# A change to a kernel

A Trainium2 kernel in raw Bass. Each change is traced through the code before it is run; then its result is given, and at the end why.

## The inputs

From the reference program:

~~~python
kernel_name = 'mk_recurrent_d2_jaxref_r8_d9c046'
~~~

The reference program's inputs, by name, type and shape:

~~~text
L0_attn_x: float32 [4, 1024, 128]
L0_attn_Wq: float32 [128, 128]
L0_attn_bq: float32 [128]
L0_attn_Wk: float32 [128, 128]
L0_attn_bk: float32 [128]
L0_attn_Wv: float32 [128, 128]
L0_attn_bv: float32 [128]
L0_attn_Wo: float32 [128, 128]
L0_attn_bo: float32 [128]
L0_attn_rel_table: float32 [255, 8]
L0_ffn_gate_w: float32 [128, 8]
L0_ffn_gate_b: float32 [8]
L0_ffn_expert_w: float32 [8, 128, 128]
L0_ffn_expert_b: float32 [8, 128]
L1_attn_Wq: float32 [128, 128]
L1_attn_Wk: float32 [128, 128]
L1_attn_Wv: float32 [128, 128]
L1_attn_Wo: float32 [128, 128]
L1_attn_lq1: float32 [8]
L1_attn_lk1: float32 [8]
L1_attn_lq2: float32 [8]
L1_attn_lk2: float32 [8]
L1_ffn_router_w: float32 [8, 128]
L1_ffn_w1: float32 [8, 256, 128]
L1_ffn_b1: float32 [8, 256]
L1_ffn_w2: float32 [8, 128, 256]
L1_ffn_b2: float32 [8, 128]
~~~

## The kernel

This version passes the check below. Parts that the changes do not touch are left out, as marked.

~~~python
# ... lines 1 to 5 stand in the diff
BF16 = mybir.dt.bfloat16
ALU = mybir.AluOpType
ACT = mybir.ActivationFunctionType
AX = mybir.AxisListType
P = 128
B, S, D = 4, 1024, 128
T = B * S
GROUP = 512
GT = GROUP // P
GROUPS = T // GROUP
H = 16
DH = 8
PAIRS = H // 2
NB = S // P
SLOTS = 6
QPART = [0, 0, 0, 1, 1, 2]
KPART = [0, 1, 2, 0, 1, 0]
ROWS = SLOTS * DH
KD = 2 * ROWS
KM = KD + 3
MAXLEN = 128
CH = 4
HALF = P // 2
CQ = HALF // CH
Y0 = P + HALF - 1
YW = Y0 + 2 * P
E = 8
FF = 256
LAMBDA_INIT = 0.8 - 0.6 * float(np.exp(-0.3 * 6))
EPS = 1e-5
SCALE = float(DH) ** -0.5
BIG = 1e30
# ... lines 38 to 92 stand in the diff
        def sb(name, shape, dt=F32):
            return ctx.enter_context(nc.sbuf_tensor(name, shape, dt))
        def sem(name):
            return ctx.enter_context(nc.semaphore(name))
        def dram(name, shape, dt=F32):
            return nc.dram_tensor(name, shape, dt, kind="Internal").ap()
        bank = ctx.enter_context(nc.psum_tensor("bank", [P, 8, 512], F32))
        eye = sb("eye", [P, P])
        eye_b = sb("eye_b", [P, P], BF16)
        mask_f = sb("mask_f", [P, 2, P])
# ... lines 103 to 118 stand in the diff
        lam_s = sb("lam_s", [P, 4])
        w = {}
        for n in ("q", "k", "v", "o"):
# ... lines 122 to 132 stand in the diff
        QP = sb("QP", [KD, QR, H, P], BF16)
        VV = sb("VV", [P, 2, NB, 168])
        newton = sb("newton", [P, 8])
        x_mid = dram("x_mid", (T, D))
        g_dram = dram("g_dram", (T, D))
        qk_dram = dram("qk_dram", (3, B, 3, D, S), BF16)
# ... lines 139 to 154 stand in the diff
            @block.sync
            def _(sp):
                for dst, src in loads:
                    sp.dma_start(dst, src).then_inc(weights_in, 16)
            @block.gpsimd
            def _(pool):
                pool.memset(QS[:, :, :, :, :], 0.0)
# ... lines 162 to 167 stand in the diff
                pool.drain()
            @block.vector
            def _(dve):
# ... lines 171 to 186 left out
                dve.tensor_reduce(lam_s[:, 0:2], lam_w[:, :, :], AX.X, ALU.add).then_inc(lam_sum, 1)
# ... lines 188 to 190 left out
                dve.tensor_scalar(lam_s[:, 3:4], lam_s[:, 2:3], -LAMBDA_INIT, None, ALU.add).then_inc(setup_done, 1)
            @block.scalar
# ... lines 193 to 198 stand in the diff
            t = newton[:, 0:n]
# ... lines 200 to 206 stand in the diff
                dve.tensor_tensor(t, t, v, ALU.mult)
                dve.drain()
                dve.scalar_tensor_tensor(y, t, 1.5, y, ALU.add, ALU.mult)
            dve.drain()
        def token_stage(layer, x_src, stage):
            n = f"t{layer}_"
            streams = 3 if layer == 0 else 2
            def local(name, shape, dt=F32):
                return stage.enter_context(nc.sbuf_tensor(f"{n}{name}", shape, dt))
# ... lines 216 to 238 left out
            x_in, x_free = sem(n + "x_in"), sem(n + "x_free")
            xn_ready, xt_psum, xt_ready = sem(n + "xn_ready"), sem(n + "xt_psum"), sem(n + "xt_ready")
            proj_psum, proj_used = sem(n + "proj_psum"), sem(n + "proj_used")
            f_ready, p1_ready, r_ready, p2_ready = (sem(n + s) for s in ("f_ready", "p1_ready", "r_ready", "p2_ready"))
            parts_ready, v_ready, qk_stored, v_stored = (sem(n + s) for s in ("parts_ready", "v_ready", "qk_stored", "v_stored"))
            logits_psum, c_ready, ct_psum, ct_ready, bias_psum, bias_used = (
                sem(n + s) for s in ("logits_psum", "c_ready", "ct_psum", "ct_ready", "bias_psum", "bias_used"))
            diff_ready, odds_ready = sem(n + "diff_ready"), sem(n + "odds_ready")
# ... lines 247 to 252 stand in the diff
            g_v = g_dram.rearrange("(g t p) d -> g p t d", t=GT, p=P)
            v_v = v_dram[layer].rearrange("(g t p) d -> g p t d", t=GT, p=P)
# ... lines 255 to 270 left out
            with nc.Block() as block:
                @block.gpsimd
                def _(pool):
# ... lines 274 to 288 left out
                def _(sp):
                    def store_v(f):
                        sp.wait_ge(v_ready, f + 1)
                        sp.dma_start(v_v[f], vw[:, :, :, :].rearrange("p t h d -> p t (h d)")).then_inc(v_stored, 16)
                    def store_qk(b, c):
                        f, span = 2 * b + c, slice(c * GROUP, (c + 1) * GROUP)
                        sp.wait_ge(parts_ready, f + 1)
                        for s in range(streams):
                            sp.dma_start(qk_dram[s][b][:, :, span].rearrange("r f s -> f r s"), PARTS[:, :, s, :]).then_inc(qk_stored, 16)
# ... lines 298 to 303 stand in the diff
                    with sp.Fori(1, B) as b:
                        for c in range(2):
# ... lines 306 to 310 left out
                    sp.wait_ge(v_stored, 16 * GROUPS + 1)
                    sp.wait_ge(qk_stored, 16 * streams * GROUPS + 1)
                    sp.wait_ge(g_stored, 16 * GROUPS + 1)
                @block.scalar
                def _(act):
                    if layer == 0:
# ... lines 317 to 322 stand in the diff
                                               bias=b1[:, k, h:h + 1]).then_inc(hid_ready, 1)
                        if kind == "gate":
                            act.wait_ge(acc_ready, f + 1)
                            act.activation(GE[:, :, :], ACC[:, p, :, :], ACT.Exp, scale=-1.0).then_inc(ge_ready, 1)
                        if kind == "front" and k == 1:
                            act.wait_ge(xt_psum, f + 1)
                            act.activation(XT[:, p, :], bank[:, SMALL, :], ACT.Copy).then_inc(xt_ready, 1)
# ... lines 330 to 344 left out
                def _(pe):
# ... lines 346 to 350 left out
                    def hidden(g, p, e):
                        for h in range(2):
                            pe.wait_ge(hid_ready, g * 2 * E + 2 * e + h + 1)
                            pe.matmul(bank[:, HB + h, :], w1[:, e, h * P:(h + 1) * P], XT[:, p, :],
# ... lines 355 to 360 stand in the diff
                                if k + 1 < E:
                                    hidden(f, p, k + 1)
                                elif not (type(f) is int and f == GROUPS - 1):
                                    hidden(f + 1, 1 - p, 0)
                                pe.wait_ge(hid_ready, f * 2 * E + 2 * k + 2 + 2)
                            pe.wait_ge(y_used, f * E + k + 1)
# ... lines 367 to 409 left out
                def _(dve):
# ... lines 411 to 447 left out
                    def take_projections(f):
                        for s in range(streams):
                            dve.wait_ge(proj_psum, 3 * f + min(s, 1) + 1)
                            src = bank[:, QB + min(s, 1), :]
# ... lines 452 to 502 left out
                    def body(kind, f, p, k):
# ... lines 504 to 529 left out
                        if kind == "front" and k == 7:
                            dve.wait_ge(bias_psum, f + 1)
                            dve.tensor_copy(ACC[:, p, :, :], bank[:, SMALL, :].rearrange("p (t d) -> p t d", t=GT))\
# ... lines 533 to 544 stand in the diff
            MR = local("MR", [H, P])
            OS = local("OS", [P, 512])
            RC = local("RC", [P, H])
# ... lines 548 to 554 left out
            XG = local("XG", [P, 2, 2, P])
            TM = local("TM", [P, P])
            XO = local("XO", [P, 2, P])
            kv_in = [sem(n + f"kv_in{i}") for i in range(2)]
            q_in = [sem(n + f"q_in{i}") for i in range(QR)]
            m_in = [sem(n + f"m_in{i}") for i in range(QR)]
# ... lines 561 to 567 stand in the diff
            xg_in = [sem(n + f"xg_in{i}") for i in range(2)]
            final_done = sem(n + "final_done")
            stored = [sem(n + f"stored{i}") for i in range(2)]
            VD = DH * (1 + layer)
            VH = H if layer == 0 else PAIRS
            KVD = 16 * (2 * SLOTS * (2 - layer) + 1)
            QRUNS = [(0, 3, 0), (3, 2, 1), (5, 1, 2)]
            QD = 16 * SLOTS * (4 if layer == 0 else 2)
            RING = [len(range(i, UNITS, QR)) for i in range(QR)]
            PAIRS_OF_BATCHES = B // 2
            x_v = x_src.rearrange("(c u p) d -> c u p d", u=UNITS, p=P)
            g_v = g_dram.rearrange("(c u p) d -> c u p d", u=UNITS, p=P)
            d_v = dst.rearrange("(c u p) d -> c u p d", u=UNITS, p=P)
            v_v = v_dram[layer].rearrange("(c b j p) d -> c b p j d", b=2, j=NB, p=P)
            qk_v = qk_dram.rearrange("s (c b) r (h d) i -> s c b r h d i", b=2, d=DH)
# ... lines 583 to 592 stand in the diff
                view = dst_bank.rearrange("p (h a q) -> p h a q", h=H, a=2)
                for pair in range(PAIRS):
                    qs = QS[0:rows, q, pair, :, :].rearrange("k h (a i) -> k h a i", a=2)[:, :, :, c * CQ:(c + 1) * CQ]
# ... lines 596 to 608 stand in the diff
                                     QS[0:rows, u % QR, pair, :, :].rearrange("k h i -> k (h i)"),
                                     start=k == 0, stop=not masked, skip_group_check=True)
                if masked:
                    last = pe.matmul(dst_bank.rearrange("p (h i) -> p h i", h=4), eye_b[:, :],
                                     mask_b[:, 1:2, :].broadcast_to([P, 4, P]), start=False, stop=True,
                                     skip_group_check=True)
                return last
            with nc.Block() as block:
# ... lines 617 to 624 stand in the diff
                                for hh in range(2):
                                    row = hh * ROWS + s * DH
                                    sp.dma_start(QS[row:row + DH, r, :, hh, :], src[hh][:, :, i0:i0 + P]).then_inc(q_in[r], 16)
                                if layer == 0:
                                    for a in range(2):
                                        row = a * ROWS + s * DH
                                        i1 = i0 + a * HALF
                                        sp.dma_start(QP[row:row + DH, r, :, a * HALF:(a + 1) * HALF],
                                                     qk_v[0, c, u // NB, part].rearrange("h d i -> d h i")[:, :, i1:i1 + HALF])\
                                          .then_inc(q_in[r], 16)
                    def load_kv(c, lb):
                        sp.wait_ge(o_copied, c * UNITS + NB * lb + AHEAD - NB)
                        for v in range(2 - layer):
                            for s in range(SLOTS):
                                for hh in range(2):
                                    row = hh * ROWS + s * DH
                                    src = qk_v[1 + v, c, lb, KPART[s]].rearrange("(p h) d i -> h d p i", h=2)[hh]
                                    sp.dma_start(KS[row:row + DH, lb, v, :, :], src).then_inc(kv_in[lb], 16)
                        sp.dma_start(VV[:, lb, :, 0:VH * (VD + 1)], v_v[c][lb]).then_inc(kv_in[lb], 16)
                    with sp.Fori(0, PAIRS_OF_BATCHES) as c:
                        load_q(c, 0)
                        load_kv(c, 0)
# ... lines 647 to 693 stand in the diff
                    with pe.Fori(0, PAIRS_OF_BATCHES) as c:
                        misc = [0]
                        seen = None
                        def misc_bank():
# ... lines 698 to 721 stand in the diff
                                                     KS[0:KD, u // NB, 0, h // 2, j0:j1], start=k == 0,
                                                     stop=not diagonal, skip_group_check=True)
                                if diagonal:
                                    out_m = mb[:, 0:heads * width].rearrange("p (h j) -> p h j", h=heads)
                                    last = pe.matmul(out_m[:, :, width - P:width], eye_b[:, :],
                                                     mask_b[:, 0:1, :].broadcast_to([P, heads, P]),
                                                     start=False, stop=True, skip_group_check=True)
                                last.then_inc(max_psum, 1)
# ... lines 730 to 769 stand in the diff
                                for k in range(4):
                                    last = pe.transpose(bank[:, MISC, k * P:(k + 1) * P], OS[:, k * P:(k + 1) * P], eye[:, :])
                                last.then_inc(ob_psum, 1)
                            elif kind == "oturn":
                                misc_bank()
                                pe.wait_ge(o_normed, c * UNITS + u + 1)
                                pe.transpose(bank[:, MISC, 0:P], OF[:, :], eye[:, :]).then_inc(ot_psum, 1)
                            elif kind == "oproj":
                                pe.wait_ge(ot_ready, c * UNITS + u + 1)
                                last = pe.matmul(bank[:, MISC, P:2 * P], OT[:, :], w["o", layer][:, :],
                                                 start=True, stop=layer == 1)
                                if layer == 0:
                                    last = pe.matmul(bank[:, MISC, P:2 * P], ones_row[:, :], bo[:, :], start=False, stop=True)
                                last.then_inc(s_psum, 1)
# ... lines 784 to 790 stand in the diff
                    dve.sem_inc(final_done, 2)
# ... lines 792 to 838 stand in the diff
                                        dve.drain()
                                    dve.sem_inc(m_ready, 1)
                            elif kind == "msplit":
                                mp = MP[:, u % 2, :, :]
                                mt = bank[0:H, MISC, 0:P]
                                dve.wait_ge(m_psum, c * UNITS + u + 1)
# ... lines 845 to 895 left out
        for layer, (src, dst) in enumerate(((xf, x_mid), (x_mid, out))):
# ... lines 897 to 900 left out
def kernel(L0_attn_x, L0_attn_Wq, L0_attn_bq, L0_attn_Wk, L0_attn_bk, L0_attn_Wv, L0_attn_bv, L0_attn_Wo, L0_attn_bo,
# ... lines 902 to 935 left out
    ins = {k[3:]: nc.dram_tensor(k, v.shape, mybir.dt.from_np(v.dtype), kind="ExternalInput").ap()
# ... lines 937 to 941 left out
~~~

## The check

Each version is built for the chip and then run in the instruction-level simulator with its race detector on. The run must end, and the outputs must be finite and agree with the reference within bounds. A version can fail by a data race, a semaphore race, a deadlock, NaN or inf, wrong values, a read of memory that it has not written, or a refusal by the build. The simulator fills memory that was never written with NaN and refuses most reads of bytes that still belong to an earlier tile. The race detector takes semaphore waits and drains, with what follows from them, as order. Queue order serves between TensorE's matmuls and transposes, except in the row-tile case below; on another engine it does not order a compute instruction's write after an earlier compute instruction's read, whatever the distance. It also counts as data races, when nothing orders them, two engines on one PSUM bank and 32-partition quadrant, reads included; two matmuls from different row tiles of one tiling mode into one bank and quadrant; and two Pool instructions in which different Q7 cores both read or both write the same 16 partitions, the cores being counted from each operand's start partition. A wait on an engine's compute instruction covers its earlier compute instructions. Most reads of SBUF or PSUM bytes last written under another tensor's name are refused, padding included.

## Change 1, to the kernel above

~~~diff
--- before.py
+++ after.py
@@ -1,5 +1,6 @@
 import concourse.bass as bass
 from concourse import mybir
+from collections import namedtuple
 from contextlib import ExitStack
 import numpy as np
 F32 = mybir.dt.float32
@@ -38,55 +39,107 @@
 CLAMP = 1e18
 UNITS = 2 * NB
 MR_, XR = 3, 3
-ER = 3
+ER = 2
 QR = 3
 AHEAD = 2 * NB
 def position_table_rows(rel):
     y = np.arange(YW)
     out = [rel[np.clip(HALF * a + MAXLEN - 1 - (y - Y0), 0, 2 * MAXLEN - 2)].T for a in range(2) for _ in range(SLOTS)]
     return np.concatenate(out, 0)
+Step = namedtuple("Step", "kind u jb part n need first last", defaults=(None,) * 6)
+def block_order(layer, u):
+    k = u % NB
+    return k if layer == 0 else (NB - 1 - k // 2 if k % 2 == 0 else k // 2)
+def is_near(layer, ib, jb):
+    return layer == 0 and abs(ib - jb) <= 1
 def attention_plan(layer):
-    plan = []
-    nmax = nexp = njb = 0
+    raw = []
     for s in range(UNITS + 2):
         items = []
         if s < UNITS:
-            ib, m = s % NB, []
+            ib, m = block_order(layer, s), []
             if layer == 0:
-                m += [("max", s, jb, c) for jb in range(NB) for c in range(CH)]
-                m += [("maxt", s, None, c) for c in range(H // 4)]
+                nears = [jb for jb in range(NB) if is_near(layer, ib, jb)]
+                fars = [jb for jb in range(NB) if not is_near(layer, ib, jb)]
+                for k, jb in enumerate(fars):
+                    m += [Step("max", s, jb, c, first=k == 0) for c in range(CH)]
+                    if 0 < k <= len(nears):
+                        m += [Step("nmax", s, nears[k - 1], c) for c in range(CH)]
+                    if k < len(nears):
+                        m += [Step("near", s, nears[k], c) for c in range(CH)]
+                m[-1] = m[-1]._replace(last=True)
+                m += [Step("maxt", s, None, c) for c in range(H // 4)]
             else:
                 if ib >= 4:
-                    m += [("max", s, 0, (h, 1)) for h in range(H)]
+                    m += [Step("max", s, 0, (h, 1)) for h in range(H)]
                 heads = max(1, 4 // (ib % 4 + 1))
-                m += [("max", s, ib // 4, (h, heads)) for h in range(0, H, heads)]
+                m += [Step("max", s, ib // 4, (h, heads)) for h in range(0, H, heads)]
+            weight = {"near": 1.5, "nmax": 0.4}
+            total, at = sum(weight.get(it.kind, 1.0) for it in m), 0.0
+            for it in m:
+                at += weight.get(it.kind, 1.0)
+                items.append((at / total * 0.82, it))
+            items.append((0.86, Step("mrow", s)))
+            items.append((0.87, Step("msplit", s)))
+        if 1 <= s <= UNITS:
+            u = s - 1
+            ib = block_order(layer, u)
+            jbs = [jb for jb in range(NB if layer == 0 else ib + 1) if not is_near(layer, ib, jb)]
+            nears = [jb for jb in range(NB) if is_near(layer, ib, jb)]
+            m = []
+            for k, jb in enumerate(jbs):
+                for c in range(CH):
+                    m.append(Step("exp", u, jb, c))
+                    if k:
+                        m.append(Step("av", u, jbs[k - 1], c, first=k == 1, last=k == len(jbs) and not nears))
+            m += [Step("av", u, jbs[-1], c, first=len(jbs) == 1, last=not nears) for c in range(CH)]
+            begin, end = (0.1, 0.6) if layer == 0 else (0.0, 1.0)
             for k, it in enumerate(m):
-                items.append(((k + 0.5) / len(m) * 0.8, it + (nmax,)))
-                nmax += 1
-            items.append((0.85, ("mrow", s)))
-            items.append((0.86, ("msplit", s)))
-        if 1 <= s <= UNITS:
-            u, m = s - 1, []
-            jbs = NB if layer == 0 else u % NB + 1
-            for jb in range(jbs):
-                for c in range(CH):
-                    m.append(("exp", u, jb, c, nexp, njb + jb))
-                    nexp += 1
-                    if jb:
-                        m.append(("av", u, jb - 1, c, njb + jb - 1, jbs))
-            m += [("av", u, jbs - 1, c, njb + jbs - 1, jbs) for c in range(CH)]
-            njb += jbs
-            for k, it in enumerate(m):
-                items.append(((k + 0.5) / len(m), it))
+                items.append((begin + (k + 0.5) / len(m) * (end - begin), it))
+            if layer == 0:
+                items += [(0.02 * c, Step("mb", u, None, c)) for c in range(4)]
+                items += [(0.1 + 0.01 * k, Step("nsub", u, jb, c))
+                          for k, (jb, c) in enumerate((jb, c) for jb in nears for c in range(CH))]
+                m = []
+                for k in range(len(nears) + 1):
+                    if k < len(nears):
+                        m += [Step("nexp", u, nears[k], c) for c in range(CH)]
+                    if k:
+                        m += [Step("av", u, nears[k - 1], c, first=False, last=k == len(nears)) for c in range(CH)]
+                items += [(0.62 + 0.36 * (k + 0.5) / len(m), it) for k, it in enumerate(m)]
         if s >= 2:
-            u = s - 2
-            last = sum(NB if layer == 0 else i % NB + 1 for i in range(u + 1)) - 1
-            for at, kind in ((0.04, "ocopy"), (0.12, "oback"), (0.2, "onorm"), (0.36, "oturn"), (0.4, "oturned"),
+            for at, kind in ((0.08, "ocopy"), (0.14, "oback"), (0.2, "onorm"), (0.4, "oturn"), (0.45, "oturned"),
                              (0.55, "oproj"), (0.6, "final")):
-                items.append((at, (kind, u, last)))
+                items.append((at, Step(kind, s - 2)))
         items.sort(key=lambda x: x[0])
-        plan += [it for _, it in items]
-    return plan, nmax, nexp, njb
+        raw += [it for _, it in items]
+    count = {"max": 0, "act": 0, "nsub": 0, "nexp": 0, "far": 0, "av": 0}
+    made, plan = {}, []
+    for it in raw:
+        ring = {"max": "max", "maxt": "max", "near": "act", "mb": "act", "exp": "act", "nsub": "nsub", "nexp": "nexp"}.get(it.kind)
+        if ring:
+            it = it._replace(n=count[ring])
+            count[ring] += 1
+            made[it.kind, it.u, it.jb, it.part] = it.n
+        if it.kind == "exp":
+            if it.part == 0:
+                made["far", it.u, it.jb] = count["far"]
+                count["far"] += 1
+            it = it._replace(need=made["far", it.u, it.jb])
+        elif it.kind == "nmax":
+            it = it._replace(need=made["near", it.u, it.jb, it.part])
+        elif it.kind == "nsub":
+            it = it._replace(need=made["mb", it.u, None, 3])
+        elif it.kind == "nexp":
+            it = it._replace(need=made["nsub", it.u, it.jb, it.part])
+        elif it.kind == "av":
+            near = is_near(layer, block_order(layer, it.u), it.jb)
+            it = it._replace(need=made["nexp", it.u, it.jb, CH - 1] if near else made["exp", it.u, it.jb, it.part],
+                             n=None if near else made["far", it.u, it.jb])
+        elif it.kind == "ocopy" and layer == 1:
+            it = it._replace(need=made["far", it.u, block_order(layer, it.u)])
+        plan.append(it)
+    return plan, count
 def build(nc, ins, out):
     ctx = ExitStack()
     with ctx:
@@ -103,16 +156,13 @@
         mask_b = sb("mask_b", [P, 2, P], BF16)
         rank = sb("rank", [P, GT, E])
         levels = sb("levels", [KD, 2])
-        rel_f = sb("rel_f", [KD, YW])
-        rel_r = sb("rel_r", [KD, YW])
-        rel_p = sb("rel_p", [KD, YW], BF16)
-        rel_p2 = sb("rel_p2", [KD, YW], BF16)
         rel_t = sb("rel_t", [KD, YW], BF16)
         col = sb("col", [P, 5])
         bk2 = sb("bk2", [P, 2])
         bv = sb("bv", [P, D])
         bo = sb("bo", [1, D])
         ones_row = sb("ones_row", [1, P])
+        add3 = sb("add3", [KM, P], BF16)
         gate_b = sb("gate_b", [P, E])
         lam_in = sb("lam_in", [P, 4, DH])
         lam_w = sb("lam_w", [P, 2, DH])
@@ -122,11 +172,7 @@
             for layer in range(2):
                 w[n, layer] = sb(f"w{n}{layer}", [P, P])
         gate_w = [sb("gate_w0", [P, E]), sb("gate_w1", [P, E])]
-        exp_w = sb("exp_w", [P, E, P])
         out_b = [sb("out_b0", [E, P]), sb("out_b1", [E, P])]
-        w1 = sb("w1", [P, E, FF])
-        b1 = sb("b1", [P, E, 2])
-        w2 = sb("w2", [P, E, 2, P])
         VA = [sb("VA0", [P, GT, H, DH + 1]), sb("VA1", [P, GT, PAIRS, 2 * DH + 1])]
         KS = sb("KS", [P, 2, 2, PAIRS, S], BF16)
         QS = sb("QS", [P, QR, PAIRS, 2, P], BF16)
@@ -139,16 +185,23 @@
         v_dram = [dram("v_dram0", (T, H * (DH + 1))), dram("v_dram1", (T, PAIRS * (2 * DH + 1)))]
         weights_in = sem("weights_in")
         waited = sem("waited")
+        sp_waited = sem("sp_waited")
         setup_done = sem("setup_done")
         lam_exp = sem("lam_exp")
         lam_sum = sem("lam_sum")
+        setup = ctx.enter_context(ExitStack())
+        def setup_sb(name, shape, dt=F32):
+            return setup.enter_context(nc.sbuf_tensor(name, shape, dt))
+        rel_f = setup_sb("rel_f", [KD, YW])
+        rel_r = setup_sb("rel_r", [KD, YW])
+        rel_p = setup_sb("rel_p", [KD, YW], BF16)
+        rel_p2 = setup_sb("rel_p2", [KD, YW], BF16)
         loads = [
             (eye[:, :], ins["eye"]), (mask_f[:, :, :], ins["mask"]), (rank[:, :, :], ins["rank"]),
             (levels[:, :], ins["levels"]), (rel_f[:, :], ins["rel"]), (col[:, 0:4], ins["cols"]),
             (bv[:, :], ins["bv"]), (bo[:, :], ins["bo"]), (gate_b[:, :], ins["gate_b"]),
             (lam_in[:, :, :], ins["lam"]), (gate_w[0][:, :], ins["gate_w"]), (gate_w[1][:, :], ins["router_w"]),
-            (exp_w[:, :, :], ins["expert_w"]), (out_b[0][:, :], ins["expert_b"]), (out_b[1][:, :], ins["b2"]),
-            (w1[:, :, :], ins["w1"]), (b1[:, :, :], ins["b1"]), (w2[:, :, :, :], ins["w2"]),
+            (out_b[0][:, :], ins["expert_b"]), (out_b[1][:, :], ins["b2"]),
         ] + [(w[n, layer][:, :], ins[f"W{n}{layer}"]) for n in "qkvo" for layer in range(2)]
         LOADED = 16 * len(loads)
         with nc.Block() as block:
@@ -162,6 +215,8 @@
                 pool.memset(QP[:, :, :, :], 0.0)
                 pool.memset(KS[:, :, :, :, :], 1.0)
                 pool.memset(ones_row[:, :], 1.0)
+                pool.memset(add3[0:KD, :], 0.0)
+                pool.memset(add3[KD:KM, :], 1.0)
                 pool.memset(VA[0][:, :, :, :], 1.0)
                 pool.memset(VA[1][:, :, :, :], 1.0)
                 pool.memset(VV[:, :, :, :], 0.0).then_inc(setup_done, 1)
@@ -193,6 +248,7 @@
             def _(act):
                 act.wait_ge(lam_sum, 1)
                 act.activation(lam_s[:, 0:2], lam_s[:, 0:2], ACT.Exp).then_inc(lam_exp, 1)
+        setup.close()
         neg_lam = lam_s[:, 3:4]
         def rsqrt(dve, y, v, n):
             i32 = mybir.dt.int32
@@ -200,7 +256,7 @@
             dve.tensor_scalar(y.bitcast(i32), v.bitcast(i32), 1, None, ALU.logical_shift_right)
             dve.drain()
             dve.tensor_scalar(y.bitcast(i32), y.bitcast(i32), -1.0, float(0x5F3759DF), ALU.mult, ALU.add)
-            for _ in range(4):
+            for _ in range(3):
                 dve.drain()
                 dve.scalar_tensor_tensor(t, y, -0.5, y, ALU.mult, ALU.mult)
                 dve.drain()
@@ -247,6 +303,15 @@
             hid_psum, hid_ready = sem(n + "hid_psum"), sem(n + "hid_ready")
             y_psum, y_used = sem(n + "y_psum"), sem(n + "y_used")
             acc_ready, ge_ready, g_ready, g_stored = (sem(n + s) for s in ("acc_ready", "ge_ready", "g_ready", "g_stored"))
+            expert_in = sem(n + "expert_in")
+            if layer == 0:
+                exp_w = local("exp_w", [P, E, P])
+                expert_loads = [(exp_w[:, :, :], ins["expert_w"])]
+            else:
+                w1 = local("w1", [P, E, FF])
+                b1 = local("b1", [P, E, 2])
+                w2 = local("w2", [P, E, 2, P])
+                expert_loads = [(w1[:, :, :], ins["w1"]), (b1[:, :, :], ins["b1"]), (w2[:, :, :, :], ins["w2"])]
             SMALL, QB, KB, VB, HB, YB = 0, 1, 2, 3, 4, 6
             vw = VA[layer]
             x_v = x_src.rearrange("(g t p) d -> g p t d", t=GT, p=P)
@@ -298,6 +363,8 @@
                     def store_gate(f):
                         sp.wait_ge(g_ready, f + 1)
                         sp.dma_start(g_v[f], G[:, :, :]).then_inc(g_stored, 16)
+                    for to, src in expert_loads:
+                        sp.dma_start(to, src).then_inc(expert_in, 16)
                     for c in range(2):
                         store_v(c)
                         store_qk(0, c)
@@ -317,6 +384,8 @@
                         act.wait_ge(setup_done, 2)
                     def body(kind, f, p, k):
                         if kind == "expert" and layer == 1:
+                            if k == 0 and type(f) is int and f == 0:
+                                act.wait_ge(expert_in, 16 * len(expert_loads))
                             for h in range(2):
                                 act.wait_ge(hid_psum, f * 2 * E + 2 * k + h + 1)
                                 act.activation(HM[:, k % 2, h, :], bank[:, HB + h, :], ACT.Gelu,
@@ -355,6 +424,8 @@
                                       start=True, stop=True).then_inc(hid_psum, 1)
                     def body(kind, f, p, k):
                         if kind == "expert":
+                            if k == 0 and type(f) is int and f == 0:
+                                pe.wait_ge(expert_in, 16 * len(expert_loads))
                             if layer == 1:
                                 if k == 0 and type(f) is int and f == 0:
                                     hidden(0, 0, 0)
@@ -533,12 +604,15 @@
                                .then_inc(bias_used, 1)
                     run(dve, body)
         def attention_stage(layer, x_src, dst, stage):
-            plan, NMAX, NEXP, NJB = attention_plan(layer)
+            plan, count = attention_plan(layer)
+            NMAX, NACT, NFAR, NSUB, NNEXP = (count[k] for k in ("max", "act", "far", "nsub", "nexp"))
             n = f"a{layer}_"
             def local(name, shape, dt=F32):
                 return stage.enter_context(nc.sbuf_tensor(f"{n}{name}", shape, dt))
             EX = local("EX", [P, ER, H * P])
-            PM = local("PM", [P, 2, H, P])
+            SN = local("SN", [P, 2, 3, CH, 512])
+            MB = local("MB", [P, H, P])
+            PM = local("PM", [P, H, P])
             M2 = local("M2", [P, H, 2])
             M = local("M", [P, H])
             MP = local("MP", [H, 2, 3, P], BF16)
@@ -561,7 +635,8 @@
             max_psum, max_used = sem(n + "max_psum"), sem(n + "max_used")
             pm_ready = sem(n + "pm_ready")
             m_ready, m_psum, m_split = sem(n + "m_ready"), sem(n + "m_psum"), sem(n + "m_split")
-            exp_psum, exp_ready, av_done = sem(n + "exp_psum"), sem(n + "exp_ready"), sem(n + "av_done")
+            act_psum, act_done, av_done = sem(n + "act_psum"), sem(n + "act_done"), sem(n + "av_done")
+            nsub_done, nexp_done, av_last = sem(n + "nsub_done"), sem(n + "nexp_done"), sem(n + "av_last")
             o_copied, ob_psum, o_normed, ot_psum, ot_ready, s_psum = (
                 sem(n + s) for s in ("o_copied", "ob_psum", "o_normed", "ot_psum", "ot_ready", "s_psum"))
             misc_used = sem(n + "misc_used")
@@ -583,10 +658,18 @@
             SB, AV, MISC = MR_, 6, 7
             def ring_wait(eng, count, per_pair, c, k, ring, before):
                 eng.wait_ge(count, c * per_pair + max(k - ring + 1, 0) + before)
+            def block_of(u):
+                return block_order(layer, u)
             def near(u, jb):
-                return layer == 0 and abs(u % NB - jb) <= 1
+                return is_near(layer, block_of(u), jb)
+            def near_buffer(u, jb):
+                return SN[:, u % 2, jb - block_of(u) + 1, :, :]
+            def chunk_of(a, part):
+                return a.rearrange("p h (a c q) -> p h a c q", a=2, c=CH)[:, :, :, part, :]
+            def as_near(a):
+                return a.rearrange("p (h a q) -> p h a q", h=H, a=2)
             def kblock(rows, u, jb, pair):
-                side = 1 if layer == 0 and jb > u % NB + 1 else 0
+                side = 1 if layer == 0 and jb > block_of(u) + 1 else 0
                 return KS[0:rows, u // NB, side, pair, jb * P:(jb + 1) * P]
             def near_scores(pe, dst_bank, rows, u, jb, c):
                 q = u % QR
@@ -596,13 +679,13 @@
                     pe.matmul(view[:, 2 * pair:2 * pair + 2, :, :], kblock(rows, u, jb, pair), qs,
                               start=pair == 0, stop=False, skip_group_check=True)
                 for i in range(CQ):
-                    y = Y0 - ((u % NB - jb) * P + c * CQ + i)
+                    y = Y0 - ((block_of(u) - jb) * P + c * CQ + i)
                     qp = QP[:, q, :, :].rearrange("k h (a i) -> k h a i", a=2)[:, :, :, c * CQ + i]
                     last = pe.matmul(view[:, :, :, i], rel_t[:, y:y + P], qp, start=False, stop=i == CQ - 1,
                                      skip_group_check=True)
                 return last
             def far_scores(pe, dst_bank, rows, u, jb, quad):
-                masked = layer == 1 and u % NB == jb
+                masked = layer == 1 and block_of(u) == jb
                 for k in range(2):
                     pair = 2 * quad + k
                     last = pe.matmul(dst_bank[:, k * 2 * P:(k + 1) * 2 * P], kblock(rows, u, jb, pair),
@@ -617,8 +700,9 @@
                 @block.sync
                 def _(sp):
                     def load_q(c, u):
-                        r, i0 = u % QR, u % NB * P
+                        r, i0 = u % QR, block_of(u) * P
                         ring_wait(sp, o_copied, UNITS, c, u, QR, AHEAD)
+                        sp.sem_inc(sp_waited, 1)
                         for s0, ns, part in QRUNS:
                             src = qk_v[0, c, u // NB, part].rearrange("(p h) d i -> h d p i", h=2)
                             for s in range(s0, s0 + ns):
@@ -647,47 +731,71 @@
                         load_q(c, 1)
                         load_q(c, 2)
                         for it in plan:
-                            u = it[1]
-                            if it[0] == "msplit":
+                            u = it.u
+                            if it.kind == "msplit":
                                 sp.wait_ge(m_split, c * UNITS + u + 1)
                                 for k in range(3):
                                     sp.dma_start(QS[KD + k:KD + k + 1, u % QR, :, :, :].rearrange("o p h i -> o (p h) i"),
                                                  MP[:, u % 2, k, :]).then_inc(m_in[u % QR], 16)
-                            if it[0] == "oproj":
+                            if it.kind == "oproj":
                                 if u + QR < UNITS:
                                     load_q(c, u + QR)
-                                if u == 1:
+                                if u == 0:
                                     load_kv(c, 1)
-                            if it[0] == "final":
+                            if it.kind == "final":
                                 sp.wait_ge(final_done, c * UNITS + u + 1 + 2)
-                                sp.dma_start(d_v[c][u], XO[:, u % 2, :]).then_inc(stored[u % 2], 16)
+                                sp.sem_inc(sp_waited, 1)
+                                sp.dma_start(d_v[c][u // NB * NB + block_of(u)], XO[:, u % 2, :]).then_inc(stored[u % 2], 16)
                     for r in range(2):
                         sp.wait_ge(stored[r], 16 * B * NB // 2 + 1)
                 @block.gpsimd
                 def _(pool):
+                    def load_xg(c, u):
+                        r, row = u % 2, u // NB * NB + block_of(u)
+                        pool.wait_ge(final_done, c * UNITS + u + 1)
+                        pool.sem_inc(waited, 1)
+                        pool.dma_start(XG[:, r, 0, :], x_v[c][row]).then_inc(xg_in[r], 16)
+                        pool.dma_start(XG[:, r, 1, :], g_v[c][row]).then_inc(xg_in[r], 16)
                     with pool.Fori(0, PAIRS_OF_BATCHES) as c:
-                        for u in range(UNITS):
-                            r = u % 2
-                            pool.wait_ge(final_done, c * UNITS + u + 1)
-                            pool.sem_inc(waited, 1)
-                            pool.dma_start(XG[:, r, 0, :], x_v[c][u]).then_inc(xg_in[r], 16)
-                            pool.dma_start(XG[:, r, 1, :], g_v[c][u]).then_inc(xg_in[r], 16)
+                        load_xg(c, 0)
+                        load_xg(c, 1)
+                        for it in plan:
+                            if it.kind == "nsub":
+                                pool.wait_ge(act_done, c * NACT + it.need + 1 + XR)
+                                sn = as_near(near_buffer(it.u, it.jb)[:, it.part, :])
+                                pool.tensor_tensor(sn, sn, chunk_of(MB[:, :, :], it.part), ALU.add).then_inc(nsub_done, 1)
+                            elif it.kind == "final" and it.u + 2 < UNITS:
+                                load_xg(c, it.u + 2)
                 @block.scalar
                 def _(act):
                     with act.Fori(0, PAIRS_OF_BATCHES) as c:
                         for it in plan:
-                            if it[0] == "exp":
-                                _, u, jb, part, ne, nj = it
-                                act.wait_ge(exp_psum, c * NEXP + ne + 1)
+                            kind, u, jb, part = it.kind, it.u, it.jb, it.part
+                            if kind in ("near", "mb", "exp"):
+                                act.wait_ge(act_psum, c * NACT + it.n + 1)
+                                src = bank[:, SB + it.n % XR, :]
+                            if kind == "near":
+                                act.activation(near_buffer(u, jb)[:, part, :], src, ACT.Copy).then_inc(act_done, 1)
+                            elif kind == "mb":
+                                act.activation(MB[:, 4 * part:4 * part + 4, :].rearrange("p h i -> p (h i)"), src, ACT.Copy)\
+                                   .then_inc(act_done, 1)
+                            elif kind == "exp":
                                 if part == 0:
-                                    ring_wait(act, av_done, NJB, c, nj, ER, ER)
-                                act.activation(EX[:, nj % ER, part * 512:(part + 1) * 512], bank[:, SB + ne % XR, :],
-                                               ACT.Exp, scale=SCALE).then_inc(exp_ready, 1)
-                            elif it[0] == "ocopy":
-                                act.wait_ge(av_done, c * NJB + it[2] + 1 + ER)
+                                    ring_wait(act, av_done, NFAR, c, it.need, ER, ER)
+                                act.activation(EX[:, it.need % ER, part * 512:(part + 1) * 512], src, ACT.Exp, scale=SCALE)\
+                                   .then_inc(act_done, 1)
+                            elif kind == "nexp":
+                                act.wait_ge(nsub_done, c * NSUB + it.need + 1)
+                                sn = near_buffer(u, jb)[:, part, :]
+                                act.activation(sn, sn, ACT.Exp, scale=SCALE).then_inc(nexp_done, 1)
+                            elif kind == "ocopy":
+                                if layer == 0:
+                                    act.wait_ge(av_last, c * UNITS + u + 1)
+                                else:
+                                    act.wait_ge(av_done, c * NFAR + it.need + 1 + ER)
                                 act.activation(OS[:, :], bank[:, AV, :], ACT.Copy).then_inc(o_copied, 1)
-                            elif it[0] == "oturned":
-                                act.wait_ge(ot_psum, c * UNITS + it[1] + 1)
+                            elif kind == "oturned":
+                                act.wait_ge(ot_psum, c * UNITS + u + 1)
                                 act.activation(OT[:, :], bank[:, MISC, 0:P], ACT.Copy).then_inc(ot_ready, 1)
                 @block.tensor
                 def _(pe):
@@ -698,24 +806,27 @@
                             pe.wait_ge(misc_used, c * 3 * UNITS + misc[0] + 1)
                             misc[0] += 1
                         for it in plan:
-                            kind, u = it[0], it[1]
+                            kind, u, jb, part = it.kind, it.u, it.jb, it.part
                             r = u % QR
+                            if kind in ("max", "near") and seen != u:
+                                seen = u
+                                pe.wait_ge(q_in[r], QD * (RING[r] * c + u // QR + 1))
+                                if u % NB == 0:
+                                    pe.wait_ge(kv_in[u // NB], KVD * (c + 1))
                             if kind in ("max", "maxt"):
-                                nm = it[4]
-                                if seen != u:
-                                    pe.wait_ge(q_in[r], QD * (RING[r] * c + u // QR + 1))
-                                    if u % NB == 0:
-                                        pe.wait_ge(kv_in[u // NB], KVD * (c + 1))
-                                seen = u
-                                ring_wait(pe, max_used, NMAX, c, nm, MR_, MR_)
-                                mb = bank[:, nm % MR_, :]
+                                ring_wait(pe, max_used, NMAX, c, it.n, MR_, MR_)
+                                mb = bank[:, it.n % MR_, :]
+                            if kind in ("near", "mb", "exp"):
+                                ring_wait(pe, act_done, NACT, c, it.n, XR, XR)
+                                eb = bank[:, SB + it.n % XR, :]
                             if kind == "max" and layer == 0:
-                                scores = near_scores if near(u, it[2]) else far_scores
-                                scores(pe, mb, KD, u, it[2], it[3]).then_inc(max_psum, 1)
+                                far_scores(pe, mb, KD, u, jb, part).then_inc(max_psum, 1)
+                            elif kind == "near":
+                                near_scores(pe, eb, KD, u, jb, part).then_inc(act_psum, 1)
                             elif kind == "max":
-                                _, _, part, (h0, heads), _ = it
-                                j0, j1 = part * 512, min((part + 1) * 512, (u % NB + 1) * P)
-                                width, diagonal = j1 - j0, j1 == (u % NB + 1) * P
+                                h0, heads = part
+                                j0, j1 = jb * 512, min((jb + 1) * 512, (block_of(u) + 1) * P)
+                                width, diagonal = j1 - j0, j1 == (block_of(u) + 1) * P
                                 for k in range(heads):
                                     h = h0 + k
                                     last = pe.matmul(mb[:, k * width:(k + 1) * width], QS[0:KD, r, h // 2, h % 2, :],
@@ -730,40 +841,48 @@
                             elif kind == "maxt":
                                 pe.wait_ge(pm_ready, c * UNITS + u + 1)
                                 for k in range(4):
-                                    last = pe.transpose(mb[:, k * P:(k + 1) * P], PM[:, u % 2, 4 * it[3] + k, :], eye[:, :])
+                                    last = pe.transpose(mb[:, k * P:(k + 1) * P], PM[:, 4 * part + k, :], eye[:, :])
                                 last.then_inc(max_psum, 1)
                             elif kind == "mrow":
                                 misc_bank()
                                 pe.wait_ge(m_ready, c * UNITS + u + 1)
                                 pe.transpose(bank[0:H, MISC, 0:P], M[:, :], eye[:, :]).then_inc(m_psum, 1)
+                            elif kind == "mb":
+                                if part == 0:
+                                    pe.wait_ge(m_in[r], 48 * (RING[r] * c + u // QR + 1))
+                                for k in range(2):
+                                    last = pe.matmul(eb[:, k * 2 * P:(k + 1) * 2 * P], add3[:, :],
+                                                     QS[0:KM, r, 2 * part + k, :, :].rearrange("k h i -> k (h i)"),
+                                                     start=True, stop=True)
+                                last.then_inc(act_psum, 1)
                             elif kind == "exp":
-                                _, _, jb, part, ne, nj = it
-                                if jb == 0 and part == 0:
+                                if layer == 1 and jb == 0 and part == 0:
                                     pe.wait_ge(m_in[r], 48 * (RING[r] * c + u // QR + 1))
-                                ring_wait(pe, exp_ready, NEXP, c, ne, XR, XR)
-                                scores = near_scores if near(u, jb) else far_scores
-                                scores(pe, bank[:, SB + ne % XR, :], KM, u, jb, part).then_inc(exp_psum, 1)
+                                far_scores(pe, eb, KM, u, jb, part).then_inc(act_psum, 1)
                             elif kind == "av":
-                                _, _, jb, part, nj, njb = it
-                                if part == 0 or not near(u, jb):
-                                    pe.wait_ge(exp_ready, c * NEXP + 4 * nj + (CH if near(u, jb) else part + 1) + XR)
-                                if jb == 0 and part == 0:
+                                if near(u, jb):
+                                    if part == 0:
+                                        pe.wait_ge(nexp_done, c * NNEXP + it.need + 1)
+                                else:
+                                    pe.wait_ge(act_done, c * NACT + it.need + 1 + XR)
+                                if it.first and part == 0:
                                     pe.wait_ge(o_copied, c * UNITS + u + AHEAD)
                                 for k in range(4):
                                     h = 4 * part + k
                                     dst_o = bank[32 * k:32 * k + 32, AV, part * P:(part + 1) * P]
                                     vo = (h if layer == 0 else h // 2) * (VD + 1)
-                                    ex = EX[:, nj % ER, :]
                                     if near(u, jb):
-                                        ex = ex.rearrange("p (c h a q) -> p h a c q", c=CH, h=H, a=2)[:, h]
+                                        ex = near_buffer(u, jb).rearrange("p c (h a q) -> p h a c q", h=H, a=2)[:, h]
                                         dst_o = dst_o.rearrange("p (a c q) -> p a c q", a=2, c=CH)
                                     else:
-                                        ex = ex[:, h * P:(h + 1) * P]
+                                        ex = EX[:, it.n % ER, h * P:(h + 1) * P]
                                     last = pe.matmul(dst_o, VV[:, u // NB, jb, vo:vo + 32], ex,
-                                                     start=jb == 0 and part == 0, stop=jb == njb - 1,
+                                                     start=bool(it.first) and part == 0, stop=bool(it.last),
                                                      skip_group_check=True)
-                                if part == CH - 1:
+                                if part == CH - 1 and not near(u, jb):
                                     last.then_inc(av_done, 1)
+                                elif part == CH - 1 and it.last:
+                                    last.then_inc(av_last, 1)
                             elif kind == "oback":
                                 misc_bank()
                                 pe.wait_ge(o_copied, c * UNITS + u + 1 + AHEAD)
@@ -784,7 +903,7 @@
                 @block.vector
                 def _(dve):
                     dve.sem_inc(max_used, MR_)
-                    dve.sem_inc(exp_ready, XR)
+                    dve.sem_inc(act_done, XR)
                     dve.sem_inc(av_done, ER)
                     dve.sem_inc(o_copied, AHEAD)
                     dve.sem_inc(misc_used, 1)
@@ -792,47 +911,41 @@
                     dve.sem_inc(stored[0], 1)
                     dve.sem_inc(stored[1], 1)
                     with dve.Fori(0, PAIRS_OF_BATCHES) as c:
-                        for i, it in enumerate(plan):
-                            kind, u = it[0], it[1]
+                        for it in plan:
+                            kind, u, jb, part = it.kind, it.u, it.jb, it.part
                             if kind in ("max", "maxt"):
-                                nm = it[4]
-                                mb = bank[:, nm % MR_, :]
-                            if kind == "max" and layer == 0:
-                                _, _, jb, part, _ = it
-                                if part == 0:
+                                dve.wait_ge(max_psum, c * NMAX + it.n + 1)
+                                mb = bank[:, it.n % MR_, :]
+                            if kind in ("max", "nmax") and layer == 0:
+                                if kind == "max":
+                                    pm = PM[:, 4 * part:4 * part + 4, :].rearrange("p h i -> p (h i)")
+                                    if it.first:
+                                        last = dve.tensor_copy(pm, mb)
+                                    else:
+                                        last = dve.tensor_tensor(pm, mb, pm, ALU.max)
+                                    last.then_inc(max_used, 1)
+                                else:
+                                    dve.wait_ge(act_done, c * NACT + it.need + 1 + XR)
+                                    pm = chunk_of(PM[:, :, :], part)
+                                    last = dve.tensor_tensor(pm, as_near(near_buffer(u, jb)[:, part, :]), pm, ALU.max)
+                                if part == CH - 1:
                                     dve.drain()
-                                dve.wait_ge(max_psum, c * NMAX + nm + 1)
-                                if near(u, jb):
-                                    pm = PM[:, u % 2, :, :].rearrange("p h (a c q) -> p h a c q", a=2, c=CH)[:, :, :, part, :]
-                                    sc = mb.rearrange("p (h a q) -> p h a q", h=H, a=2)
-                                else:
-                                    pm = PM[:, u % 2, 4 * part:4 * part + 4, :].rearrange("p h i -> p (h i)")
-                                    sc = mb
-                                if jb == 0:
-                                    last = dve.tensor_copy(pm, sc)
-                                else:
-                                    last = dve.tensor_tensor(pm, sc, pm, ALU.max)
-                                last.then_inc(max_used, 1)
-                                if jb == NB - 1 and part == CH - 1:
-                                    dve.drain()
+                                if it.last:
                                     dve.sem_inc(pm_ready, 1)
                             elif kind == "maxt":
-                                part = it[3]
-                                dve.wait_ge(max_psum, c * NMAX + nm + 1)
                                 dve.tensor_reduce(M[:, 4 * part:4 * part + 4], mb.rearrange("p (h j) -> p h j", h=4),
                                                   AX.X, ALU.max).then_inc(max_used, 1)
                                 if part == 3:
                                     dve.drain()
                                     dve.sem_inc(m_ready, 1)
                             elif kind == "max":
-                                _, _, part, (h0, heads), _ = it
-                                width = min((part + 1) * 512, (u % NB + 1) * P) - part * 512
-                                two = u % NB >= 4
-                                target = M2[:, h0:h0 + heads, part] if two else M[:, h0:h0 + heads]
-                                dve.wait_ge(max_psum, c * NMAX + nm + 1)
+                                (h0, heads), ib = part, block_of(u)
+                                width = min((jb + 1) * 512, (ib + 1) * P) - jb * 512
+                                two = ib >= 4
+                                target = M2[:, h0:h0 + heads, jb] if two else M[:, h0:h0 + heads]
                                 dve.tensor_reduce(target, mb[:, 0:heads * width].rearrange("p (h j) -> p h j", h=heads),
                                                   AX.X, ALU.max).then_inc(max_used, 1)
-                                if h0 + heads == H and part == u % NB // 4:
+                                if h0 + heads == H and jb == ib // 4:
                                     dve.drain()
                                     if two:
                                         dve.tensor_tensor(M[:, :], M2[:, :, 0], M2[:, :, 1], ALU.max)
~~~

### Trace

1. Hunks in order.
- `Step` namedtuple; `ER` 3→2; `attention_plan` gains kinds near, nmax, mb, nsub, nexp; `block_order` permutes layer 1.
- `rel_f/r/p/p2` move to a `setup` stack closed after setup; `add3` [KM, P] bf16 is new; `exp_w, w1, b1, w2` become token-stage locals on `expert_in`.
- Pool memsets `add3[0:KD]` and `add3[KD:KM]`; `rsqrt` runs 3 iterations.
- Attention: new `SN`, `MB`; `PM` single; semaphores `act_psum, act_done, nsub_done, nexp_done, av_last, sp_waited`.
- SP: `load_kv(c, 1)` at u == 0; permuted rows. Pool: `load_xg`, nsub. ACT: near, mb, nexp. PE: near, mb, av. DVE: nmax, drains.

2. Legality. KD = 96, KM = 99. `add3[96:99]` starts at partition 96, a quadrant start. nsub on Pool reads `SN` and `MB`, both SBUF from partition 0. nmax on DVE has two SBUF inputs from partition 0. `near_buffer(...).rearrange("p c (h a q) -> p h a c q")[:, h]` has three free dims.

3. The two `add3` memsets on Pool. Counted from each start partition, the first uses cores 0–5 on partitions 0–95, the second core 0 on 96–98. No 16 partitions are shared. Both precede the `VV` memset carrying `setup_done`, which covers earlier Pool instructions.

4. Space per partition. Added in attention: `SN` 2·3·4·512·4 = 49152, `MB` 8192. Removed: one `EX` slot 8192, half of `PM` 8192, `exp_w` 4096, `w1` 8192, `w2` 8192, `b1` 64, rel buffers (YW = 447) 1788·2 + 894·2 = 5364. Net about +15 KiB. The total cannot be formed, since some locals are left out.

5. Expert weights. SP loads them first; PE and ACT wait `expert_in` at k == 0, f == 0, before `hidden(0, 0, 0)`. Whether `run` passes f = 0 as an int is left out; the same test already guards `hidden(0, 0, 0)`, whose omission would stall the kernel, so the branch is taken.

6. Plan order, layer 0. ib = 3: nears [2,3,4], fars [0,1,5,6,7]. Order: max0, near2, max1, nmax2, near3, max5, nmax3, near4, max6, nmax4, max7. Weight 20 + 18 + 4.8 + 4 = 46.8. The first near sits at 5.5/46.8·0.82 = 0.096, the last at 30.8/46.8·0.82 = 0.54. `m[-1]` is a far max part 3, so `last` falls after its drain and `pm_ready` follows every nmax drain. In the next slot mb(u) sits at 0–0.06, nsub at 0.10–0.21, exp and far av at 0.1–0.6, nexp and near av from 0.62.

7. `PM` single buffer: can max(u+1) `tensor_copy` overwrite while maxt(u) transposes read? DVE's maxt reduces wait `max_psum` on those transposes and precede the copy in DVE order. Closed.

8. Act ring, banks 3–5. PE waits `act_done ≥ c·NACT + n + 1` with preload 3, meaning item n−3 is copied. For n < 2 the clamp `max(k−2, 0) + 3` demands more, satisfied by the previous trip. ACT waits `act_psum` n+1. Both sides follow plan order, so no cycle arises.

9. `MB` write after read: mb(u+1) on ACT against Pool nsub(u). ACT ran nexp(u) at ≥ 0.62 of the previous slot, waiting `nsub_done` up to the last nsub(u). The mb(u+1) copy follows that wait. Closed. The read side: nsub waits `act_done ≥ need+1+XR` with need = mb part 3, which also covers the near copies made earlier on ACT.

10. `SN` reuse: near(u+2) on ACT, slot u+2 at ≥ 0.096, against PE's near av(u) in slot u+1. `ocopy(u)` sits at 0.08 and waits `act.wait_ge(av_last, c*UNITS+u+1)`. Is 0.08 always earlier? For ib = 0 or 7: six fars, two nears, weight 24+12+3.2+4 = 43.2, first near at 5.5/43.2·0.82 = 0.104. It is earlier in both cases. Across c, ocopy(14) and ocopy(15) precede near(0) and near(1). ACT's own nexp(u) write is covered because av waited `nexp_done`.

11. `SN`: Pool nsub(u) writes in place what DVE nmax(u) read. The chain is nmax, drain, `pm_ready`, PE maxt, msplit, `m_split`, SP DMA, `m_in`, PE mb part 0, `act_psum`, ACT, `act_done`, Pool. Ordered. Pool's neighbours: each nsub uses cores aligned from partition 0 on 128 partitions, writing disjoint chunks. nexp waits its own nsub; near av part 0 waits nexp part 3.

12. Values. mb sums rows 96–98 of `QS` through `add3`; rows 0–95 are multiplied by 0 and are finite. The output [j, (h i)] lands in `MB[h, i]`, and `chunk_of` selects i = (a, part, q), matching `as_near`. This equals the old KM contraction against `KS` rows of 1.0. Two start=True matmuls in one bank write disjoint halves with no later accumulation. Three Newton steps take 3.4e-2 to 1.7e-3, 4.6e-6, 3e-11.

13. AV bank. `first` is on the first far av (k == 1); `start` only at part 0, one matmul per quadrant k. Parts 1–3 overwrite on cleared bits. In layer 1 with ib = 0, `jbs[-1]` is both first and last. `av_done` counts far blocks only, matching NFAR. `av_last` fires once per unit in layer 0, on the last near part 3. First av waits `o_copied ≥ u+16`, i.e. ocopy(u−1), which sits at 0.08 on ACT, before the first av.

14. `EX` ring of 2. exp(far nj) part 0 waits `av_done ≥ nj+1`, so av(nj−2) is done. PE order: exp(k,0), av(k−1,0), …; av(k−2,3) came in the previous group. No cycle. Layer 1 ocopy uses far(u, ib), the last block.

15. `load_kv(c, 1)` at oproj(0) waits `o_copied ≥ 16c+16`, all ocopies of trip c−1, already met. It precedes `load_q(c, 4)` and msplit(2) at 0.87 without blocking on later work. `load_q(u+3)` waits for ocopy(u), which follows mb(u) and exp(u) on PE through `av_last` or `av_done`.

16. Pool `load_xg(u+2)` waits `final_done ≥ u+3`, final(u) at 0.6 of slot u+2. nsub(u+2) comes in the next slot. final(u) depends on oproj(u) on PE at 0.55, which needs only nexp of earlier slots. No cycle. Rows `u//NB*NB + block_of(u)` agree for loads and stores; layer 1 order 7,0,6,1,5,2,4,3 is a permutation.

17. Semaphore waits. `m_in` is waited at mb part 0 in layer 0, before every exp at ≥ 0.1. The added `sp.sem_inc(sp_waited, 1)` after waits has no waiter. `act_done` is raised by ACT alone after the DVE preload of 3; every wait is at least 3, so meeting it needs the preload, since ACT first needs PE past that wait. The DVE lines for onorm and final are left out.

18. Weighing. No printed line yields a fault. The riskiest new access is the near copy into `SN`, closed by the `av_last` wait in `ocopy` at 0.08. Residual risks are the SBUF total (about +15 KiB) and races in lines left out. The forecast is a pass.

Verdict before the run: it passes the check (chance of passing: 66 in 100).

### Result

The version failed with a data race.

~~~text
RaceCondition: Serialization hazard (Pool instruction with Q7 core 6 writing SBUF partitions 96-111 then Pool instruction with Q7 core 0 writing SBUF partitions 96-111): the earlier instruction is Pool instruction #7 and engine Pool is only synchronized with Pool instructions through #4 when the current instruction issues; two Q7 cores both reading, or both writing, the same 16 SBUF partitions at the same time can corrupt data and hang the Pool engine (seen on trn2 hardware). Make the Pool engine wait for the earlier instruction's completion before it issues the current one.
Earlier instruction:
I-78 :  PL Memset out=[dt.bfloat16@KS_set:[[32768, 128], [1, 32768]]] mode=Const constant=16256 
Current instruction:
I-81 :  PL Memset out=[dt.bfloat16@add3_set+12288:[[128, 3], [1, 128]]] mode=Const constant=16256 
~~~

## Trying a fix

The message pairs `pool.memset(KS[:, :, :, :, :], 1.0)` (I-78, Pool #7, partitions 0–127) with `pool.memset(add3[KD:KM, :], 1.0)` (I-81, 3 partitions). Cores are counted from the operand's start: in `KS`, 96–111 belong to core 6, but in `add3[96:99]` core 0 starts at 96. Pool is synchronized only through #4, so nothing separates them. Trace step 3 compared only the two `add3` memsets. The later full-height `VA` and `VV` memsets would meet core 0 in the same way, so one drain before the line would not do. A repair must remove the start at 96. Filling all of `add3` with 1.0, draining, then writing 0.0 to `add3[0:KD]` starts every memset at partition 0. The printed nsub operands already start there.

~~~diff
--- before.py
+++ after.py
@@ -216,6 +216,7 @@
                 pool.memset(KS[:, :, :, :, :], 1.0)
                 pool.memset(ones_row[:, :], 1.0)
+                pool.memset(add3[:, :], 1.0)
+                pool.drain()
                 pool.memset(add3[0:KD, :], 0.0)
-                pool.memset(add3[KD:KM, :], 1.0)
                 pool.memset(VA[0][:, :, :, :], 1.0)
                 pool.memset(VA[1][:, :, :, :], 1.0)
~~~

Every printed Pool memset now starts at partition 0, so each core keeps its own 16 partitions, before and after `add3`. The drain orders the overlapping writes on partitions 0–95; rows 96–98 keep 1.0. No space or semaphore count changes, and `setup_done` still follows. The main risk is a second fault hidden behind setup, in the new near, mb, nsub and nexp chain or in left-out lines; the printed waits appear to close it. Chance of passing: 74 in 100.

The patched version passed the check.

The run confirms that the core conflict is gone; the patched version was not run on a chip. The patch cures the fault and adds one drain in setup, with every part of the change kept. "A repair must remove the start at 96" is false: drains on both sides of that memset would also order it. Whether the new drain is needed was not tested alone. No other printed place needs mending.

## Why change 1 failed

The deciding rule is in the check's description: two Pool instructions in which different Q7 cores write the same 16 partitions must be ordered, whatever tensors they write. Before the change every printed setup memset started at partition 0, so each group of 16 partitions stayed with one core and needed no order. The Trainium skill, GPSIMD Engine Reference, confirms that consecutive Pool instructions are no barrier between cores.

The trace in hindsight. Step 3 went wrong: "the first uses cores 0–5 on partitions 0–95, the second core 0 on 96–98. No 16 partitions are shared." That is right for these two memsets, but the step left out the memsets into other tensors, although the rule goes by partition group and core, not by bytes.

The same hunk prints those neighbours. `QP` has 96 partitions and stays below the group, while `KS` before and `VA[0]` after span 128. The only printed `pool.drain()` of the failing version comes after the `VV` memset. The `setup_done` argument in step 3 orders later readers, not Pool against itself. Step 2 called partition 96 legal and looked no further. Step 18's "No printed line yields a fault" was thus false.

Step 6 also miscounts: for ib = 3 the last near ends at weight 33.2, so it sits at 33.2/46.8·0.82 = 0.58, not at 30.8 and 0.54. The failure does not rest on that number.

The trace named no fault, and the patched version keeps all the attention code unchanged.

To carry over. When a change adds a Pool instruction whose operand starts at a partition other than 0, map its cores from that start partition and compare them with every Pool instruction before and after it that covers the same 16-partition group, in any tensor, with no drain or completion wait between the two. Where different cores both read or both write the group, the two instructions must be ordered, or their start partitions changed so that the cores agree.
